# A change to a kernel

A Trainium2 kernel in raw Bass. Each change is traced through the code before it is run; then its result is given, and at the end why.

## The inputs

From the reference program:

~~~python
kernel_name = 'mk_metaformer_d1_conv_nhwc512_r4_4f874f'
~~~

The reference program's inputs, by name, type and shape:

~~~text
x: float32 [8, 16, 16, 128]
L0_conv_w_qkv: float32 [128, 384]
L0_conv_q_gamma: float32 [16]
L0_conv_q_beta: float32 [16]
L0_conv_k_gamma: float32 [16]
L0_conv_k_beta: float32 [16]
L0_ffn_gate_w: float32 [8, 128]
L0_ffn_gate_b: float32 [8]
L0_ffn_w1: float32 [8, 128, 512]
L0_ffn_b1: float32 [8, 512]
L0_ffn_w2: float32 [8, 512, 128]
L0_ffn_b2: float32 [8, 128]
~~~

## The kernel

This version passes the check below. Parts that the changes do not touch are left out, as marked.

~~~python
from contextlib import ExitStack
import numpy as np
import concourse.bass as bass
from concourse import mybir
F32 = mybir.dt.float32
F16 = mybir.dt.float16
BF16 = mybir.dt.bfloat16
I32 = mybir.dt.int32
U16 = mybir.dt.uint16
U32 = mybir.dt.uint32
ALU = mybir.AluOpType
ACT = mybir.ActivationFunctionType
AX = mybir.AxisListType.X
P = 128
HEADS, DH = 8, 16
# ... lines 16 to 23 stand in the diff
    T = B * N
    E, _, HID = w1.shape
    NT = T // P
    TPB = N // P
    HC = HID // P
    CAP = int(CAP_FACTOR * T / E)
    CHUNKS = [(c * P, min(P, CAP - c * P)) for c in range(-(-CAP // P))]
    NC = len(CHUNKS)
    LAST, HALF = NC - 1, P // 2
    assert CHUNKS[LAST][1] <= HALF and E % 2 == 0
    TE = NT * E
    ROW = C + 2 * E
    SPILL = (2 + E) * T
    MAJ = 32
    SUB = P // MAJ
# ... lines 39 to 47 stand in the diff
    QUARTERS = [(q * NT // 4, (q + 1) * NT // 4) for q in range(4)]
    X_PARTS = [(0, 1), (1, 2), (2, B // 2), (B // 2, B)]
    def part_of(b):
        return next(n for n, (_, end) in enumerate(X_PARTS) if b < end)
    assert C == P and TE == P and HEADS * DH == C
    x_d = x.rearrange("b l w c -> (b l w) c").rearrange("(t p) c -> p t c", p=P)
    out_rows = out.rearrange("b l w c -> (b l w) c")
    out_d = out_rows.rearrange("(t p) c -> p t c", p=P)
    table = nc.dram_tensor("table", [T, ROW], F32, kind="Internal").ap()
    table_d = table.rearrange("(t p) c -> p t c", p=P)
    parts = nc.dram_tensor("parts", [SPILL + (E // 2 + 1) * P, C], F32, kind="Internal").ap()
    parts_d = parts[0:2 * T, :].rearrange("(k t p) c -> p k t c", k=2, p=P)
    parts_flat = parts[0:2 * T, :].rearrange("(p t) c -> p (t c)", p=P)
    with ExitStack() as ctx:
        def sb(name, shape, dt=F32):
            return ctx.enter_context(nc.sbuf_tensor(name, shape, dt))
        def sem(name):
            return ctx.enter_context(nc.semaphore(name))
# ... lines 66 to 71 left out
        b2_sb = sb("b2_sb", [P, E, C])
        w1_sb = sb("w1_sb", [C, E, HID])
        w2_sb = sb("w2_sb", [P, E, HC, C])
        ident = sb("ident", [P, P])
        ones = sb("ones", [P, P])
        head_mask = sb("head_mask", [P, P])
        sqrt_first = sb("sqrt_first", [P, 1])
        head_mean = sb("head_mean", [P, P])
        upto = sb("upto", [P, P], BF16)
        warm_rhs = sb("warm_rhs", [P, 512], BF16)
# ... lines 82 to 88 stand in the diff
        token16 = sb("token16", [P, NT], F16)
        iota_maj = sb("iota_maj", [P, MAJ, NT], U16)
        iota_cm = sb("iota_cm", [P, CM, NT], U16)
# ... lines 92 to 98 stand in the diff
        eps = sb("eps", [P, 2])
        zero1 = sb("zero1", [P, 1])
        col_mean = sb("col_mean", [P, P])
        w_h = sb("w_h", [C, 3 * C])
        w_c = sb("w_c", [C, 3 * C])
        w_sum = sb("w_sum", [C, 2 * HEADS])
        q_rows = sb("q_rows", [1, 2, HEADS, DH])
        q_cols = sb("q_cols", [P, 2])
        kbeta_rows = sb("kbeta_rows", [P, HEADS, DH])
# ... lines 108 to 112 left out
        xT = sb("xT", [C, T])
        q_work = sb("q_work", [P, 2, T])
# ... lines 115 to 130 left out
        rows = sb("rows", [P, NT, ROW])
# ... lines 132 to 140 left out
        prob = sb("prob", [P, NT, E])
        g1 = sb("g1", [P, NT, E])
        g2 = sb("g2", [P, NT, E])
        g3 = sb("g3", [P, NT, E])
        g4 = sb("g4", [P, NT, E])
        s1 = sb("s1", [P, NT])
        s2 = sb("s2", [P, NT])
        s3 = sb("s3", [P, NT])
        s4 = sb("s4", [P, NT])
        s5 = sb("s5", [P, NT])
        choice = sb("choice", [P, NT, E])
# ... lines 152 to 166 stand in the diff
        fits = sb("fits", [P, E, NT])
        first_rows = sb("first_rows", [P, 1], U32)
        first_gather = w_h[:, 0:ROW]
        pos = sb("pos", [P, E, NT])
        slot = sb("slot", [P, E, NT], U16)
        maj = sb("maj", [P, E, NT], U16)
        cm = sb("cm", [P, E, NT], U16)
        oh_maj = sb("oh_maj", [P, E, MAJ, NT], F16)
        oh_cm = sb("oh_cm", [P, E, CM, NT], F16)
        oh_tok = sb("oh_tok", [P, E, CM, NT], F16)
        grid = [sb(f"grid{g}", [P, SUB, e1 - e0, NC], F16) for g, (e0, e1) in enumerate(GROUPS)]
# ... lines 178 to 182 left out
        xgT = sb("xgT", [C, 2, CAP])
        hid = sb("hid", [P, 2, HC, CAP])
# ... lines 185 to 192 left out
        banks = [ctx.enter_context(nc.psum_tensor(f"bank{i}", [P, 512], F32)) for i in range(8)]
        ps_T, ps_q, ps_kv, ps_d, ps_o, ps_T1, ps_qss, misc = banks
# ... lines 195 to 203 left out
        ps_cnt = banks[7]
        x_in = [sem(f"x_in{n}") for n in range(len(X_PARTS))]
        wqkv_in, vecs_in, gate_in, b_in, w1_in, w2_in = (sem(n) for n in (
            "wqkv_in", "vecs_in", "gate_in", "b_in", "w1_in", "w2_in"))
        pool_step, dve_step = sem("pool_step"), sem("dve_step")
        ident_ready, const_ready, warm_ready = sem("ident_ready"), sem("const_ready"), sem("warm_ready")
        wh_ready, wv_ready, wmean_done, wc_ready, vec_ready, gatec_ready = (
            sem("wh_ready"), sem("wv_ready"), sem("wmean_done"), sem("wc_ready"), sem("vec_ready"), sem("gatec_ready"))
        rows_ready = sem("rows_ready")
        cols_T, cols_ready, eps_ready = sem("cols_T"), sem("cols_ready"), sem("eps_ready")
        gate_T, b1T_done = sem("gate_T"), sem("b1T_done")
        var_ready, std_ready, rstd_ready = sem("var_ready"), sem("std_ready"), sem("rstd_ready")
        T_done, T_copied = sem("T_done"), sem("T_copied")
        q_done, q_copied, kv_done, kv_copied = sem("q_done"), sem("q_copied"), sem("kv_done"), sem("kv_copied")
        qss_done, kqvar_ready, kqstd_ready, kqrstd_ready, kn_ready = (
            sem("qss_done"), sem("kqvar_ready"), sem("kqstd_ready"), sem("kqrstd_ready"), sem("kn_ready"))
        d_done, dots_ready, o_done, o_used, x1_ready = (
            sem("d_done"), sem("dots_ready"), sem("o_done"), sem("o_used"), sem("x1_ready"))
        var2_ready, std2_ready, shift2_ready, x2_ready = (
            sem("var2_ready"), sem("std2_ready"), sem("shift2_ready"), sem("x2_ready"))
        T1_done, T1_copied, logit_done = sem("T1_done"), sem("T1_copied"), sem("logit_done")
        shifted_ready, exp_ready, routed_ready = sem("shifted_ready"), sem("exp_ready"), sem("routed_ready")
        compared, summed, member_ready, run_done = (
            sem("compared"), sem("summed"), sem("member_ready"), sem("run_done"))
        onehot_ready, grid_done, grid_ready, index_done, index_ready = (
            sem("onehot_ready"), sem("grid_done"), sem("grid_ready"), sem("index_done"), sem("index_ready"))
        pair_gathered = [sem(f"pair_gathered{g}") for g in range(E // 2)]
# ... lines 231 to 237 stand in the diff
        second_in = [sem(f"second_in{q}") for q in range(4)]
        summed_out, out_done = sem("summed_out"), sem("out_done")
        block = ctx.enter_context(nc.Block())
        def img(b):
            return slice(b * TPB, (b + 1) * TPB)
        def cols(b):
            return slice(b * N, (b + 1) * N)
        def xg_chunk(e, c):
            if c < LAST:
# ... lines 247 to 254 left out
        def index_at(e, c):
            e0, _ = group_of(e)
# ... lines 257 to 264 left out
        def _(sp):
            for n, (b0, b1_) in enumerate(X_PARTS):
# ... lines 267 to 270 left out
                if n == 1:
                    for k, v in enumerate((q_gamma, q_beta, k_gamma, k_beta)):
# ... lines 273 to 282 left out
            for n in range(4):
                sp.dma_start(parts_flat[:, n * 8 * C:(n + 1) * 8 * C], zeros[:, :]).then_inc(cleared, 16)
            sp.wait_ge(x2_ready, NT)
            sp.wait_ge(routed_ready, 2)
            sp.dma_start(table_d, rows[:, :, :]).then_inc(table_out, 16)
            sp.wait_ge(table_out, 16)
            sp.wait_ge(cleared, 64)
            sp.wait_ge(put_early, 16 * EARLY_PUTS)
            for q, (t0, t1) in enumerate(QUARTERS):
                sp.dma_start(first_part[:, t0:t1, :], parts_d[:, 0, t0:t1, :]).then_inc(first_in[q], 16)
            sp.wait_ge(put_last, 16 * NC)
            for q, (t0, t1) in enumerate(QUARTERS):
                sp.dma_start(second_part[:, t0:t1, :], parts_d[:, 1, t0:t1, :]).then_inc(second_in[q], 16)
            for q, (t0, t1) in enumerate(QUARTERS):
                sp.wait_ge(summed_out, q + 1)
                sp.dma_start(out_d[:, t0:t1, :], x1[:, t0:t1, :]).then_inc(out_done, 16)
            sp.wait_ge(out_done, 64)
        @block.gpsimd
        def _(pool):
            steps = [0]
            def link(ins):
                steps[0] += 1
                ins.then_inc(pool_step, 1)
                pool.wait_ge(pool_step, steps[0])
# ... lines 307 to 309 left out
            link(pool.memset(ident[:, :], 0.0))
            pool.affine_select(out=ident[:, :], in_=ident[:, :], compare_op=ALU.not_equal, fill=1.0,
                               base=0, pattern=[[-1, P]], channel_multiplier=1).then_inc(ident_ready, 1)
            pool.memset(col_mean[:, :], 1.0 / C)
            link(pool.memset(ones[:, :], 1.0))
            hm = head_mask[:, :].rearrange("p (h d) -> p h d", d=DH)
            link(pool.affine_select(out=hm, in_=ones[:, :].rearrange("p (h d) -> p h d", d=DH),
                                    compare_op=ALU.is_ge, fill=0.0, base=0,
                                    pattern=[[-DH, HEADS], [0, DH]], channel_multiplier=1))
# ... lines 319 to 342 stand in the diff
                pool.affine_select(out=own_block[:, :], in_=own_block[:, :], compare_op=ALU.is_ge, fill=0.0, base=MAJ - 1,
# ... lines 344 to 354 stand in the diff
                pool.wait_ge(kv_copied, 4 * b + 2)
                pool.wait_ge(kqrstd_ready, b + 1)
                link(pool.tensor_tensor(by_head(kn[:, img(b), :]), by_head(kv[:, img(b), 0:C]),
                                        kq_rstd[:, img(b), 0, :].unsqueeze(3).broadcast_to([P, TPB, HEADS, DH]), ALU.mult))
                pool.tensor_tensor(by_head(kn[:, img(b), :]), by_head(kn[:, img(b), :]),
                                   vecs[:, 2, :].unsqueeze(1).unsqueeze(1).broadcast_to([P, TPB, HEADS, DH]),
                                   ALU.mult).then_inc(kn_ready, 1)
            def residual(b):
                pool.wait_ge(o_used, b + 1)
                pool.tensor_tensor(x1[:, img(b), :], att[:, img(b), :], xb[:, img(b), :], ALU.add).then_inc(x1_ready, 1)
            pool.memset(zeros[:, :], 0.0).then_inc(zeros_ready, 1)
            pool.memset(y_tail[:, :, :], 0.0)
            pool.iota(tail_rows[:, :], [[P, TAILS]], base=SPILL, channel_multiplier=1)
            pool.iota(third_up[:, :], [[T, E]], base=3 * T, channel_multiplier=0, allow_small_or_imprecise_dtypes=True)
            pool.iota(spill_id[:, :, :], [[P, NT], [T, E]], base=2 * T, channel_multiplier=1,
                      allow_small_or_imprecise_dtypes=True)
            pool.wait_ge(vecs_in, 64)
            pool.tensor_copy(kbeta_rows[:, :, :],
                             vecs[:, 3, :].unsqueeze(1).broadcast_to([P, HEADS, DH])).then_inc(vec_ready, 1)
            for s in range(STEPS):
                if live(s - 3):
# ... lines 376 to 382 stand in the diff
                    pool.indirect_dma_start(
                        out=xg_chunk(e, c), out_offset=None, in_=table,
                        in_offset=bass.IndirectOffsetOnAxis(ap=index[:, index_at(e, c):index_at(e, c) + 1], axis=0)).then_inc(gathered[e], 16)
                else:
                    pool.indirect_dma_start(
# ... lines 388 to 401 stand in the diff
                    pool.wait_ge(cleared, 64)
                for c in range(LAST):
                    at = e % 2 * LAST + c
                    pool.wait_ge(y_ready, NC * e + c + 1)
                    pool.indirect_dma_start(
                        out=parts, out_offset=bass.IndirectOffsetOnAxis(
                            ap=xg_rows[:, e // 2, at, C + E + e:C + E + e + 1], axis=0),
                        in_=y[:, e, c, :], in_offset=None).then_inc(done, 16)
                if e % 2 == 1 or e == E - 2:
                    tail, _ = tail_of(e)
# ... lines 412 to 416 left out
            pool.wait_ge(table_out, 16)
            pool.indirect_dma_start(out=first_gather, out_offset=None, in_=table,
                                    in_offset=bass.IndirectOffsetOnAxis(ap=first_rows[:, 0:1], axis=0)
# ... lines 420 to 424 left out
            assert sum(GATHERS_AFTER) == len(order)
# ... lines 426 to 434 left out
        def _(act):
            def copy_xT(b):
                act.wait_ge(T_done, b + 1)
                act.activation(xT[:, cols(b)], ps_T[:, 0:N], ACT.Copy).then_inc(T_copied, 1)
# ... lines 439 to 444 left out
            act.activation(w_h[:, 2 * C:3 * C], wqkv[:, 2 * C:3 * C], ACT.Copy).then_inc(wv_ready, 1)
# ... lines 446 to 448 left out
            act.activation(q_rows[:, :, :, :], vecs[0:1, 0:2, :].unsqueeze(2).broadcast_to([1, 2, HEADS, DH]),
                           ACT.Copy).then_inc(rows_ready, 1)
            act.wait_ge(cols_T, 1)
            act.activation(q_cols[:, :], ps_small[:, 0:2], ACT.Copy).then_inc(cols_ready, 1)
            act.wait_ge(cols_ready, 1)
            for s in range(STEPS):
# ... lines 455 to 458 left out
                if live(s):
                    act.wait_ge(q_done, s + 1)
                    act.activation(qsqT[:, cols(s)], ps_q[:, 0:N], ACT.Square).then_inc(q_copied, 1)
                    act.activation(qT[:, cols(s)], ps_q[:, 0:N], ACT.Copy, scale=q_cols[:, 0:1]).then_inc(q_copied, 1)
# ... lines 463 to 466 left out
                if live(s):
                    src = ps_kv[:, :].rearrange("p (t c) -> p t c", t=TPB)
                    act.wait_ge(kv_done, s + 1)
                    act.activation(ksq[:, img(s), :], src[:, :, 0:C], ACT.Square).then_inc(kv_copied, 1)
                    act.activation(kv[:, img(s), 0:C], src[:, :, 0:C], ACT.Copy).then_inc(kv_copied, 1)
                    act.wait_ge(rstd_ready, s + 1)
                    for i in range(TPB):
                        t = s * TPB + i
                        act.activation(kv[:, t, C:2 * C], src[:, i, C:2 * C], ACT.Copy,
                                       scale=rstd[:, t:t + 1]).then_inc(kv_copied, 1)
                if live(s - 4):
                    act.wait_ge(T1_done, s - 3)
                    act.activation(x1T[:, cols(s - 4)], ps_T1[:, 0:N], ACT.Copy).then_inc(T1_copied, 1)
            act.wait_ge(var2_ready, 1)
            act.activation(std2[:, :], mv2[:, :, 1], ACT.Sqrt, bias=eps[:, 1:2]).then_inc(std2_ready, 1)
            act.wait_ge(shifted_ready, 1)
            act.activation(expd[:, :, :], shifted[:, :, :], ACT.Exp).then_inc(exp_ready, 1)
            act.wait_ge(shift2_ready, 1)
            for t in range(NT):
                act.activation(rows[:, t, 0:C], x1[:, t, :], ACT.Identity, bias=shift2[:, t:t + 1],
                               scale=rstd2[:, t:t + 1]).then_inc(x2_ready, 1)
# ... lines 488 to 493 stand in the diff
                if e == 1:
                    tokens_in(1)
                for c in range(HC):
                    act.wait_ge(h_done, HC * e + c + 1)
                    if e >= 2 and c == 0:
                        act.wait_ge(y_done, NC * (e - 1))
                    act.activation(hid[:, e % 2, c, :], ps_h[c][:, 0:CAP], ACT.Gelu,
                                   bias=b1T[:, e * HC + c:e * HC + c + 1]).then_inc(h_ready, 1)
        @block.vector
        def _(dve):
            steps = [0]
            def link(ins):
                steps[0] += 1
                ins.then_inc(dve_step, 1)
                dve.wait_ge(dve_step, steps[0])
# ... lines 509 to 516 left out
            def stats_rest(b):
                dve.wait_ge(var_ready, b + 1)
                dve.tensor_scalar(eps_var[:, img(b)], mv[:, img(b), 1], LN_C_EPS, LN_H_EPS, ALU.add, ALU.mult)
# ... lines 520 to 524 left out
            link(dve.tensor_reduce(w_sum[:, :], wv, AX, ALU.add))
            dve.scalar_tensor_tensor(w_h[:, 0:2 * C].rearrange("p (h d) -> p h d", d=DH),
                                     w_sum[:, :].unsqueeze(2).broadcast_to([C, 2 * HEADS, DH]), -1.0 / DH, wv,
                                     ALU.mult, ALU.add).then_inc(wh_ready, 1)
# ... lines 529 to 532 left out
            dve.tensor_tensor(w_c[:, :], w_h[:, :], ps_T1[:, 0:3 * C], ALU.subtract).then_inc(wc_ready, 1)
# ... lines 534 to 536 left out
            for s in range(STEPS):
                if live(s - 1):
                    b = s - 1
                    token_part = eps_var[:, img(b)].unsqueeze(2).broadcast_to([P, TPB, HEADS])
                    dve.wait_ge(kv_copied, 4 * b + 1)
                    link(dve.tensor_reduce(kss[:, img(b), :], ksq[:, img(b), :].rearrange("p t (h d) -> p t h d", d=DH),
                                           AX, ALU.add))
                    dve.scalar_tensor_tensor(kq_var[:, img(b), 0, :], kss[:, img(b), :], 1.0 / DH, token_part,
                                             ALU.mult, ALU.add)
                    dve.wait_ge(qss_done, b + 1)
                    dve.scalar_tensor_tensor(kq_var[:, img(b), 1, :],
                                             ps_qss[:, 0:TPB * HEADS].rearrange("p (t h) -> p t h", h=HEADS), 1.0 / DH,
                                             token_part, ALU.mult, ALU.add).then_inc(kqvar_ready, 1)
                if s == 1:
                    dve.wait_ge(gate_in, 32)
                    link(dve.tensor_reduce(gate_sum[:, :], gate_rows[:, :], AX, ALU.add))
                    dve.scalar_tensor_tensor(gate_c[:, :], gate_sum[:, :].broadcast_to([E, C]), -1.0 / C, gate_rows[:, :],
                                             ALU.mult, ALU.add).then_inc(gatec_ready, 1)
# ... lines 555 to 557 left out
                if live(s - 3):
# ... lines 559 to 561 left out
                    dve.tensor_tensor(att[:, img(b), :].rearrange("p t (h d) -> p t h d", d=DH),
                                      ps_o[:, 0:TPB * P].rearrange("p (t h d) -> p t h d", h=HEADS, d=DH),
                                      kq_rstd[:, img(b), 1, :].unsqueeze(3).broadcast_to([P, TPB, HEADS, DH]), ALU.mult)
                    dve.tensor_tensor(xb[:, img(b), :], x_sb[:, img(b), :],
                                      ps_o[:, TPB * P:TPB * P + P].unsqueeze(1).broadcast_to([P, TPB, P]),
                                      ALU.add).then_inc(o_used, 1)
# ... lines 568 to 570 left out
                if live(s - 2):
                    b = s - 2
                    dve.wait_ge(d_done, b + 1)
                    dve.tensor_tensor(dots[:, b, :], ps_d[:, 0:P], head_mean[:, :], ALU.mult).then_inc(dots_ready, 1)
# ... lines 575 to 590 left out
            def per_tile(s):
                return s[:, :].unsqueeze(2).broadcast_to([P, NT, E])
            dve.wait_ge(logit_done, B)
            link(dve.tensor_tensor(logit[:, :, :], ps_logit.rearrange("p (t e) -> p t e", e=E), per_tile(rstd2), ALU.mult))
            link(dve.tensor_tensor(logit[:, :, :], logit[:, :, :],
                                   gate_bias[:, :].unsqueeze(1).broadcast_to([P, NT, E]), ALU.add))
            link(dve.tensor_reduce(s1[:, :], logit[:, :, :], AX, ALU.max))
            dve.tensor_tensor(shifted[:, :, :], logit[:, :, :], per_tile(s1), ALU.subtract).then_inc(shifted_ready, 1)
            dve.scalar_tensor_tensor(shift2[:, :], mv2[:, :, 0], -1.0, rstd2[:, :], ALU.mult, ALU.mult).then_inc(shift2_ready, 1)
            dve.wait_ge(exp_ready, 1)
            dve.scalar_tensor_tensor(g1[:, :, :], expd[:, :, :], 1.0, expd[:, :, :], ALU.is_lt, ALU.mult)
            link(dve.tensor_scalar(g2[:, :, :], expd[:, :, :], 1.0, None, ALU.is_ge))
            dve.tensor_reduce(s2[:, :], g1[:, :, :], AX, ALU.max)
            link(dve.tensor_reduce(s3[:, :], g2[:, :, :], AX, ALU.add))
            link(dve.scalar_tensor_tensor(s4[:, :], s3[:, :], TOPK - 0.5, s2[:, :], ALU.is_ge, ALU.max))
# ... lines 606 to 612 stand in the diff
            dve.tensor_tensor(g1[:, :, :], expd[:, :, :], per_tile(s4), ALU.is_gt)
            link(dve.tensor_tensor(g3[:, :, :], g3[:, :, :], per_tile(s5), ALU.add))
# ... lines 615 to 665 stand in the diff
                                   ALU.mult, ALU.add).then_inc(member_ready, 1)
            link(dve.tensor_scalar(last_equal[:, :, :], member[:, 1], -FAR, None, ALU.mult))
            dve.wait_ge(run_done, 1)
            run = ps_run.rearrange("p (k e t) -> p k e t", k=2, e=E)
            dve.scalar_tensor_tensor(fits[:, :, :], run[:, 1], float(CAP), last_equal[:, :, :], ALU.is_le, ALU.mult)
            link(dve.tensor_scalar(pos[:, :, :], run[:, 1], float(CAP), FAR - 1.0, ALU.min, ALU.add))
            link(dve.tensor_tensor(pos[:, :, :], pos[:, :, :], run[:, 0], ALU.add))
# ... lines 673 to 678 stand in the diff
                link(dve.tensor_tensor(oh_cm[:, e0:e1, :, t0:t1],
                                       cm[:, e0:e1, t0:t1].unsqueeze(2).broadcast_to([P, m, CM, n]),
                                       iota_cm[:, :, t0:t1].unsqueeze(1).broadcast_to([P, m, CM, n]), ALU.is_equal))
                dve.tensor_tensor(oh_tok[:, e0:e1, :, t0:t1].rearrange("p e n t -> p (e n) t"),
                                  oh_cm[:, e0:e1, :, t0:t1].rearrange("p e n t -> p (e n) t"),
                                  token16[:, t0:t1].unsqueeze(1).broadcast_to([P, m * CM, n]), ALU.mult)
            def onehot_maj(g, t0=0, t1=NT):
                e0, e1 = GROUPS[g]
                m, n = e1 - e0, t1 - t0
                dve.tensor_tensor(oh_maj[:, e0:e1, :, t0:t1],
                                  maj[:, e0:e1, t0:t1].unsqueeze(2).broadcast_to([P, m, MAJ, n]),
                                  iota_maj[:, :, t0:t1].unsqueeze(1).broadcast_to([P, m, MAJ, n]),
                                  ALU.is_equal).then_inc(onehot_ready, 1)
            def copy_grid(g):
                e0, e1 = GROUPS[g]
                m = e1 - e0
                rows_of = slice(0, MAJ * m)
                dve.wait_ge(grid_done, g + 1)
                dve.tensor_tensor(grid[g][rows_of, :, :, :],
                                  ps_grids[g][rows_of, 0:CM * m].rearrange("p (e c b) -> p b e c", b=SUB, c=NC),
                                  own_block[rows_of, 0:m].unsqueeze(1).unsqueeze(3).broadcast_to([MAJ * m, SUB, m, NC]),
                                  ALU.mult).then_inc(grid_ready, 1)
# ... lines 701 to 708 left out
            def tokens_in(e):
# ... lines 710 to 712 left out
                dve.tensor_copy(xgT[:, e % 2, :], ps_x[:, 0:CAP]).then_inc(xgT_ready, 1)
            def weigh_bias(e):
                at, last = e % 2 * HALF, CHUNKS[LAST][1]
                tail = slice(at, at + last)
# ... lines 717 to 721 left out
                dve.tensor_copy(tail_rows[to:to + last, slot_of:slot_of + 1],
                                xg_rows[tail, e // 2, 2 * LAST, C + E + e:C + E + e + 1])
                dve.tensor_tensor(wb2[:, e % 2, 0:LAST, :], b2_sb[:, e, :].unsqueeze(1).broadcast_to([P, LAST, C]),
                                  xg[:, e // 2, mine, C + e:C + e + 1].broadcast_to([P, LAST, C]), ALU.mult)
                link(dve.tensor_scalar(wb2[tail, e % 2, LAST, :], b2_sb[tail, e, :], xg[tail, e // 2, 2 * LAST, C + e:C + e + 1],
                                       None, ALU.mult))
            def tokens_out(e):
                for c, (_, n) in enumerate(CHUNKS):
# ... lines 730 to 734 left out
                    dve.scalar_tensor_tensor(target, ps_ys[(NC * e + c) % 2][own, 0:C],
                                             xg_chunk(e, c)[:, C + e:C + e + 1], wb2[own, e % 2, c, :],
                                             ALU.mult, ALU.add).then_inc(y_ready, 1)
# ... lines 738 to 761 left out
            for q, (t0, t1) in enumerate(QUARTERS):
                dve.wait_ge(first_in[q], 16)
                ins = dve.tensor_tensor(x1[:, t0:t1, :], x1[:, t0:t1, :], first_part[:, t0:t1, :], ALU.add)
            link(ins)
            for q, (t0, t1) in enumerate(QUARTERS):
                dve.wait_ge(second_in[q], 16)
                dve.tensor_tensor(x1[:, t0:t1, :], x1[:, t0:t1, :], second_part[:, t0:t1, :],
                                  ALU.add).then_inc(summed_out, 1)
        @block.tensor
        def _(pe):
            def keep_warm(bank, times, width=512):
                for _ in range(times):
                    pe.matmul(bank[:, 0:width], warm_rhs[:, 0:P], warm_rhs[:, 0:width], start=True, stop=True)
# ... lines 775 to 783 left out
            def project(b):
# ... lines 785 to 792 left out
                for i in range(TPB):
                    t = b * TPB + i
                    ins = pe.matmul(ps_kv[:, i * 2 * C:(i + 1) * 2 * C], xT[:, t * P:(t + 1) * P],
                                    w_c[:, C:3 * C], start=True, stop=True)
                ins.then_inc(kv_done, 1)
            def sum_q(b):
                pe.wait_ge(q_copied, 2 * b + 1)
                if b == 0:
                    pe.wait_ge(const_ready, 1)
# ... lines 802 to 822 left out
            def attend(b):
# ... lines 824 to 831 left out
                pe.matmul(ps_o[:, TPB * P:TPB * P + P], q_cols[:, 1:2].broadcast_to([P, P]), dots[:, b, :],
# ... lines 833 to 848 left out
            keep_warm(ps_d, 4)
            transpose_x(0)
            keep_warm(ps_d, 3)
            pe.wait_ge(wv_ready, 1)
            pe.wait_ge(wh_ready, 1)
            pe.wait_ge(const_ready, 1)
# ... lines 855 to 860 left out
            keep_warm(ps_d, 2)
# ... lines 862 to 871 left out
                    correlate(s - 2)
                if s == 2:
                    pe.wait_ge(gatec_ready, 1)
                    pe.wait_ge(cols_ready, 1)
                    pe.transpose(ps_small[:, 8:8 + E], gate_c[:, :], ident[0:E, 0:E]).then_inc(gate_T, 1)
                if live(s - 4):
                    transpose_x1(s - 4)
                if live(s - 5):
                    gate(s - 5)
# ... lines 881 to 899 stand in the diff
            keep_warm(ps_kv, 1)
            pe.wait_ge(member_ready, 2)
            pe.matmul(ps_run, ones16[:, :], members[:, :, :, :].rearrange("p k e t -> p (k e t)"), start=False, stop=False)
            pe.matmul(gt.rearrange("p (e t) -> p e t", e=E), minus16[:, :], all_gt, start=False, stop=False)
            pe.matmul(eq.rearrange("p (e t) -> p e t", e=E), ones16[:, :], all_gt, start=False, stop=True).then_inc(run_done, 1)
            keep_warm(ps_kv, 10)
            def find_tokens(g, t0=0, t1=NT):
                e0, e1 = GROUPS[g]
                pe.wait_ge(onehot_ready, g + 2 if g else 1 + t0 // (NT // 2))
# ... lines 909 to 911 left out
                for t in range(t0, t1):
                    ins = pe.matmul(ps_grids[g][0:MAJ * m, 0:CM * m], majors[:, :, t], minors[:, :, t],
                                    start=(t == 0), stop=(t == NT - 1))
                if t1 == NT:
                    ins.then_inc(grid_done, 1)
            def spread_tokens(g):
# ... lines 918 to 921 left out
                for b in range(SUB):
                    ins = pe.matmul(ps_indexes[g][:, 0:n], spread[0:MAJ * m, b, :],
                                    grid[g][0:MAJ * m, b, :, :].rearrange("p e c -> p (e c)"),
                                    start=(b == 0), stop=(b == SUB - 1))
                ins.then_inc(index_done, 1)
                for odd in range(2):
                    half = slice(odd * HALF, (odd + 1) * HALF)
                    for b in range(SUB // 2):
                        ins = pe.matmul(ps_tails[g][half, 0:m // 2], spread[0:MAJ * m, b, 0:HALF],
                                        grid[g][0:MAJ * m, b, odd::2, LAST], start=(b == 0), stop=(b == SUB // 2 - 1))
                ins.then_inc(index_done, 1)
            def tokens_in(e):
# ... lines 934 to 937 left out
                for c, (at, n) in enumerate(CHUNKS):
# ... lines 939 to 942 left out
            def up_chunk(e, c):
                if e >= 1:
                    pe.wait_ge(h_ready, HC * (e - 1) + c + 1)
                pe.matmul(ps_h[c][:, 0:CAP], w1_sb[:, e, c * P:(c + 1) * P], xgT[:, e % 2, :],
# ... lines 947 to 999 left out
~~~

## The check

Each version is built for the chip and then run in the instruction-level simulator with its race detector on. The run must end, and the outputs must be finite and agree with the reference within bounds. A version can fail by a data race, a semaphore race, a deadlock, NaN or inf, wrong values, a read of memory that it has not written, or a refusal by the build. The simulator fills memory that was never written with NaN and refuses most reads of bytes that still belong to an earlier tile. The race detector takes semaphore waits and drains, with what follows from them, as order. Queue order serves between TensorE's matmuls and transposes, except in the row-tile case below; on another engine it does not order a compute instruction's write after an earlier compute instruction's read, whatever the distance. It also counts as data races, when nothing orders them, two engines on one PSUM bank and 32-partition quadrant, reads included; two matmuls from different row tiles of one tiling mode into one bank and quadrant; and two Pool instructions in which different Q7 cores both read or both write the same 16 partitions, the cores being counted from each operand's start partition. A wait on an engine's compute instruction covers its earlier compute instructions. Most reads of SBUF or PSUM bytes last written under another tensor's name are refused, padding included.

## Change 1, to the kernel above

~~~diff
--- before.py
+++ after.py
@@ -16,8 +16,7 @@
 TOPK = 2
 CAP_FACTOR = 1.2
 LN_C_EPS, LN_H_EPS, LN_T_EPS = 1e-6, 1e-5, 1e-5
-UPPER_DIGITS = (4, 4, 3, 3)
-LOWER_DIGITS = (3, 3, 3, 3, 4)
+HALF_BITS, DIGIT_BITS = 15, 3
 def build(nc, x, w_qkv, q_gamma, q_beta, k_gamma, k_beta, gate_w, gate_b, w1, b1, w2, b2, out):
     B, L, W, C = x.shape
     N = L * W
@@ -39,9 +38,10 @@
     CM = NC * SUB
     GROUPS = ((0, 2), (2, 4), (4, 8))
     PER_PAIR = 2 * NC + 1
-    ROUNDS = [(half, sum(ds[i + 1:]), d) for half, ds in enumerate((UPPER_DIGITS, LOWER_DIGITS)) for i, d in enumerate(ds)]
+    PER_HALF = HALF_BITS // DIGIT_BITS
+    ROUNDS = [(half, HALF_BITS - DIGIT_BITS * (i + 1)) for half in range(2) for i in range(PER_HALF)]
     NR = len(ROUNDS)
-    CAND = 2 ** max(d for _, _, d in ROUNDS) - 1
+    CAND = 2 ** DIGIT_BITS - 1
     FAR = 4096.0
     CUTS = (0, 3 * NT // 8, 3 * NT // 4, NT)
     GATHERS_AFTER = (10, 3, 4, 3)
@@ -82,7 +82,6 @@
         ones16 = sb("ones16", [P, P], BF16)
         minus16 = sb("minus16", [P, P], BF16)
         minus_far = sb("minus_far", [P, P], BF16)
-        token_id = sb("token_id", [P, NT])
         spill_id = sb("spill_id", [P, NT, E])
         third_up = sb("third_up", [P, E])
         zeros = sb("zeros", [P, 8 * C])
@@ -92,7 +91,8 @@
         fold64 = sb("fold64", [P, P // 2])
         fold32 = sb("fold32", [P, MAJ])
         own_block = sb("own_block", [P, P // MAJ])
-        digits = sb("digits", [P, CAND, E])
+        steps_of = sb("steps_of", [P, NR, CAND, E])
+        first_cand = sb("first_cand", [P, 3, CAND, E], U16)
         tile_run = sb("tile_run", [P, 2, E, NT])
         expert_run = sb("expert_run", [P, TE])
         spread = sb("spread", [P, SUB, P], F16)
@@ -152,15 +152,15 @@
         rows_index = rows[:, :, C + E:ROW].bitcast(U32)
         upper = sb("upper", [P, NT, E], U16)
         lower = sb("lower", [P, NT, E], U16)
-        below_all = sb("below_all", [P, NT, E], U16)
-        same_upper = sb("same_upper", [P, NT, E], U16)
+        top16 = sb("top16", [P, NT, E], U16)
+        bit15 = sb("bit15", [P, NT, E], U16)
+        lower1 = sb("lower1", [P, NT, E], U16)
+        above = sb("above", [P, NT, E])
         keys = sb("keys", [P, NT, E], U16)
         cand = sb("cand", [P, 2, CAND, E], U16)
+        cand_full = sb("cand_full", [P, 2, CAND, E], U16)
         hits = sb("hits", [P, 2, CAND, NT, E], BF16)
         best = sb("best", [P, NR + 2, CAND + 1, E])
-        thr_upper = sb("thr_upper", [P, E], I32)
-        thr_lower = sb("thr_lower", [P, E], I32)
-        thr = sb("thr", [P, E], I32)
         member = sb("member", [P, 2, E, NT], BF16)
         members = sb("members", [P, 2, E, NT], BF16)
         last_equal = sb("last_equal", [P, E, NT])
@@ -231,7 +231,8 @@
         gathered = [sem(f"gathered{e}") for e in range(E)]
         xgT_done, xgT_ready, h_done, h_ready, y_done, y_ready = (
             sem("xgT_done"), sem("xgT_ready"), sem("h_done"), sem("h_ready"), sem("y_done"), sem("y_ready"))
-        table_out, cleared, chosen = sem("table_out"), sem("cleared"), sem("chosen")
+        table_out, cleared, weights_ready = sem("table_out"), sem("cleared"), sem("weights_ready")
+        search_const, count_const, slot_const = sem("search_const"), sem("count_const"), sem("slot_const")
         pool_started = sem("pool_started")
         zeros_ready, put_early, put_last = sem("zeros_ready"), sem("put_early"), sem("put_last")
         first_in = [sem(f"first_in{q}") for q in range(4)]
@@ -319,24 +320,38 @@
             link(pool.affine_select(out=hm, in_=hm, compare_op=ALU.is_ge, fill=0.0, base=DH - 1,
                                     pattern=[[DH, HEADS], [0, DH]], channel_multiplier=-1))
             pool.tensor_scalar(head_mean[:, :], head_mask[:, :], 1.0 / N, None, ALU.mult).then_inc(const_ready, 1)
-            def late_constants():
+            def search_constants():
+                pool.memset(ones16[:, :], 1.0)
+                pool.memset(minus16[:, :], -1.0)
+                pool.memset(best[:, :, 0, :], 0.0)
+                link(pool.memset(expert_run[:, :], 1.0))
+                pool.memset(expert_run[:, :].rearrange("p (t e) -> p t e", e=E)[:, :, 0:1], 0.0)
+                pool.memset(best[:, PER_HALF + 1, 0, :], 1.0)
+                for r, (half, shift) in enumerate(ROUNDS):
+                    unit = 2 ** shift if half or shift == 0 else 2 ** (shift - 1)
+                    ins = pool.iota(steps_of[:, r, :, :], [[unit, CAND], [0, E]], base=unit, channel_multiplier=0,
+                                    allow_small_or_imprecise_dtypes=True)
+                for k, (unit, base) in enumerate(((2 ** (HALF_BITS - DIGIT_BITS - 1), 0), (2 ** (HALF_BITS - DIGIT_BITS), 0),
+                                                  (2 ** (HALF_BITS - DIGIT_BITS), 1))):
+                    ins = pool.iota(first_cand[:, k, :, :], [[unit, CAND], [0, E]], base=unit + base, channel_multiplier=0,
+                                    allow_small_or_imprecise_dtypes=True)
+                ins.then_inc(search_const, 1)
+            def count_constants():
                 link(pool.memset(upto[:, :], 0.0))
                 pool.affine_select(out=upto[:, :], in_=upto[:, :], compare_op=ALU.is_ge, fill=-1.0,
                                    base=0, pattern=[[1, P]], channel_multiplier=-1)
-                pool.memset(ones16[:, :], 1.0)
-                pool.memset(minus16[:, :], -1.0)
-                pool.iota(first_rows[:, :], [[0, 1]], base=0, channel_multiplier=1)
                 link(pool.memset(minus_far[:, :], 0.0))
                 pool.affine_select(out=minus_far[:, :], in_=minus_far[:, :], compare_op=ALU.not_equal, fill=-FAR,
                                    base=0, pattern=[[-1, P]], channel_multiplier=1)
-                pool.memset(tile_run[:, :, :, :], 1.0)
-                pool.memset(best[:, :, 0, :], 0.0)
-                pool.memset(expert_run[:, :], 1.0)
-                pool.iota(digits[:, :, :], [[1, CAND], [0, E]], base=1, channel_multiplier=0, allow_small_or_imprecise_dtypes=True)
-                pool.iota(token_id[:, :], [[P, NT]], base=0, channel_multiplier=1, allow_small_or_imprecise_dtypes=True)
+                link(pool.memset(tile_run[:, :, :, :], 1.0))
+                pool.memset(tile_run[:, :, :, 0:1], 0.0).then_inc(count_const, 1)
+            def slot_constants():
+                pool.iota(first_rows[:, :], [[0, 1]], base=0, channel_multiplier=1)
                 pool.iota(token16[:, :], [[P, NT]], base=0, channel_multiplier=1, allow_small_or_imprecise_dtypes=True)
-                pool.iota(iota_maj[:, :, :], [[1, MAJ], [0, NT]], base=0, channel_multiplier=0, allow_small_or_imprecise_dtypes=True)
                 pool.iota(iota_cm[:, :, :], [[1, CM], [0, NT]], base=0, channel_multiplier=0, allow_small_or_imprecise_dtypes=True)
+                pool.iota(iota_maj[:, :, :], [[1, MAJ], [0, NT]], base=0, channel_multiplier=0,
+                          allow_small_or_imprecise_dtypes=True).then_inc(slot_const, 1)
+            def fold_constants():
                 pool.memset(spread[:, :, :], 0.0)
                 link(pool.affine_select(out=own_block[:, :], in_=ones[:, 0:P // MAJ], compare_op=ALU.is_ge, fill=0.0, base=0,
                                         pattern=[[-MAJ, P // MAJ]], channel_multiplier=1))
@@ -344,11 +359,10 @@
                                    pattern=[[MAJ, P // MAJ]], channel_multiplier=-1)
                 link(pool.tensor_tensor(fold64[:, :], ident[:, 0:P // 2], ident[:, P // 2:P], ALU.add))
                 link(pool.tensor_tensor(fold32[:, :], fold64[:, 0:MAJ], fold64[:, MAJ:2 * MAJ], ALU.add))
-                pool.memset(tile_run[:, :, :, 0:1], 0.0)
-                pool.memset(expert_run[:, :].rearrange("p (t e) -> p t e", e=E)[:, :, 0:1], 0.0)
                 for b in range(SUB):
                     ins = pool.tensor_copy(spread[:, b, b * MAJ:(b + 1) * MAJ], fold32[:, :])
-                ins.then_inc(const_ready, 1)
+                ins.then_inc(slot_const, 1)
+            constants_at = {4: search_constants, 5: count_constants, 6: slot_constants, 7: fold_constants}
             def scale_k(b):
                 def by_head(a):
                     return a.rearrange("p t (h d) -> p t h d", d=DH)
@@ -376,7 +390,8 @@
                     residual(s - 3)
                 if live(s - 1):
                     scale_k(s - 1)
-            late_constants()
+                if s in constants_at:
+                    constants_at[s]()
             def gather(e, c):
                 pool.wait_ge(index_ready, 2 * GROUPS.index(group_of(e)) + (1 if c < LAST else 2))
                 if c < LAST:
@@ -388,14 +403,6 @@
                         out=xg[:, e // 2, 2 * LAST, :], out_offset=None, in_=table,
                         in_offset=bass.IndirectOffsetOnAxis(ap=index[:, tail_index_at(e):tail_index_at(e) + 1], axis=0)
                     ).then_inc(pair_gathered[e // 2], 16)
-            pool.wait_ge(chosen, 1)
-            pool.tensor_copy(rows[:, :, C:C + E], g3[:, :, :]).then_inc(routed_ready, 1)
-            link(pool.tensor_scalar(choice[:, :, :], choice[:, :, :], float(T), None, ALU.mult))
-            link(pool.tensor_tensor(choice[:, :, :], choice[:, :, :],
-                                    third_up[:, :].unsqueeze(1).broadcast_to([P, NT, E]), ALU.subtract))
-            link(pool.tensor_tensor(choice[:, :, :], choice[:, :, :], g4[:, :, :], ALU.mult))
-            link(pool.tensor_tensor(choice[:, :, :], choice[:, :, :], spill_id[:, :, :], ALU.add))
-            pool.tensor_copy(rows_index, choice[:, :, :]).then_inc(routed_ready, 1)
             def put(e):
                 done = put_last if e == E - 1 else put_early
                 if e == 0:
@@ -488,6 +495,8 @@
             def tokens_in(e):
                 act.wait_ge(xgT_done, e + 1)
                 act.activation(xgT[:, e % 2, :], ps_x[:, 0:CAP], ACT.Copy).then_inc(xgT_ready, 1)
+            act.wait_ge(weights_ready, 1)
+            act.activation(rows[:, :, C:C + E], g3[:, :, :], ACT.Copy).then_inc(routed_ready, 1)
             act.activation(gelu_first[:, :], eps[:, 0:1], ACT.Gelu)
             tokens_in(0)
             for e in range(E):
@@ -606,7 +615,7 @@
             link(dve.tensor_tensor(g2[:, :, :], expd[:, :, :], per_tile(s4), ALU.is_equal))
             dve.tensor_scalar(s5[:, :], s3[:, :], TOPK - 0.5, None, ALU.is_lt)
             dve.tensor_reduce(s1[:, :], expd[:, :, :], AX, ALU.add)
-            dve.wait_ge(const_ready, 2)
+            dve.wait_ge(search_const, 1)
             link(dve.tensor_tensor_scan(g3[:, :, :].rearrange("p t e -> p (t e)"), expert_run[:, :],
                                         g2[:, :, :].rearrange("p t e -> p (t e)"), 0.0, ALU.mult, ALU.add))
             dve.reciprocal(s2[:, :], s1[:, :])
@@ -615,51 +624,70 @@
             dve.tensor_tensor(prob[:, :, :], expd[:, :, :], per_tile(s2), ALU.mult)
             link(dve.scalar_tensor_tensor(g4[:, :, :], g3[:, :, :], float(TOPK), g2[:, :, :], ALU.is_le, ALU.mult))
             link(dve.tensor_tensor(g4[:, :, :], g4[:, :, :], g1[:, :, :], ALU.add))
-            link(dve.tensor_tensor(g3[:, :, :], g4[:, :, :], prob[:, :, :], ALU.mult))
+            dve.tensor_tensor(g3[:, :, :], g4[:, :, :], prob[:, :, :], ALU.mult).then_inc(weights_ready, 1)
+            dve.wait_ge(weights_ready, 1)
             bits = g3[:, :, :].rearrange("p t e -> p (t e)").bitcast(U16).rearrange("p (t e h) -> p t e h", e=E, h=2)
-            link(dve.tensor_copy(upper[:, :, :], bits[:, :, :, 1]))
-            for r, (half, shift, d) in enumerate(ROUNDS):
-                n = 2 ** d - 1
-                found = best[:, r + half, 0, :]
-                if (half, r) == (1, len(UPPER_DIGITS)):
-                    upper_found = best[:, r, 0, :].unsqueeze(1).broadcast_to([P, NT, E])
-                    dve.tensor_tensor(below_all[:, :, :], upper[:, :, :], upper_found, ALU.is_gt)
-                    link(dve.tensor_tensor(same_upper[:, :, :], upper[:, :, :], upper_found, ALU.is_equal))
-                    dve.tensor_copy(thr_upper[:, :], best[:, r, 0, :])
-                    link(dve.tensor_tensor(same_upper[:, :, :], same_upper[:, :, :], lower[:, :, :], ALU.mult))
-                    dve.scalar_tensor_tensor(keys[:, :, :], below_all[:, :, :], float(2 ** 16 - 1), same_upper[:, :, :],
-                                             ALU.mult, ALU.max)
-                    dve.tensor_scalar(thr_upper[:, :], thr_upper[:, :], 16, None, ALU.logical_shift_left)
-                link(dve.scalar_tensor_tensor(cand[:, r % 2, 0:n, :], digits[:, 0:n, :], float(2 ** shift),
-                                              found.unsqueeze(1).broadcast_to([P, n, E]), ALU.mult, ALU.add))
-                source = keys if half else upper
-                for t0, t1 in zip(CUTS, CUTS[1:]):
-                    dve.tensor_tensor(hits[:, r % 2, 0:n, t0:t1, :],
-                                      source[:, t0:t1, :].unsqueeze(1).broadcast_to([P, n, t1 - t0, E]),
-                                      cand[:, r % 2, 0:n, :].unsqueeze(2).broadcast_to([P, n, t1 - t0, E]),
-                                      ALU.is_ge).then_inc(compared, 1)
+            link(dve.tensor_copy(top16[:, :, :], bits[:, :, :, 1]))
+            def beside_counts(r):
                 if r == 0:
-                    dve.tensor_copy(lower[:, :, :], bits[:, :, :, 0])
+                    dve.tensor_scalar(bit15[:, :, :], bits[:, :, :, 0], float(2 ** HALF_BITS), None, ALU.is_ge)
+                if 1 <= r < PER_HALF - 1:
+                    dve.tensor_scalar(cand_full[:, r % 2, :, :], cand[:, r % 2, :, :], 2.0, None, ALU.mult)
                 if r == 1:
+                    dve.tensor_scalar(lower[:, :, :], bits[:, :, :, 0], 2 ** HALF_BITS - 1, None, ALU.bitwise_and)
+                if r == 2:
+                    dve.tensor_scalar(lower1[:, :, :], lower[:, :, :], 1.0, None, ALU.add)
+                if r == 3:
+                    dve.scalar_tensor_tensor(upper[:, :, :], top16[:, :, :], 2.0, bit15[:, :, :], ALU.mult, ALU.add)
+                if r == 4:
                     dve.tensor_tensor_scan(choice[:, :, :].rearrange("p t e -> p (t e)"), expert_run[:, :],
-                                           g4[:, :, :].rearrange("p t e -> p (t e)"), 0.0, ALU.mult,
-                                           ALU.add).then_inc(chosen, 1)
-                if r == 2:
+                                           g4[:, :, :].rearrange("p t e -> p (t e)"), 0.0, ALU.mult, ALU.add)
+                if r == 5:
+                    dve.scalar_tensor_tensor(choice[:, :, :], choice[:, :, :], float(T),
+                                             third_up[:, :].unsqueeze(1).broadcast_to([P, NT, E]), ALU.mult, ALU.subtract)
+                if r == 6:
+                    dve.tensor_tensor(choice[:, :, :], choice[:, :, :], g4[:, :, :], ALU.mult)
+                if r == 7:
+                    dve.tensor_tensor(rows_index, choice[:, :, :], spill_id[:, :, :], ALU.add).then_inc(routed_ready, 1)
+                if r == 8:
                     dve.wait_ge(b1T_done, 1)
                     dve.tensor_copy(b1T[:, :], ps_T[:, 0:E * HC])
+            for r, (half, shift) in enumerate(ROUNDS):
+                found = best[:, r + half, 0, :]
+                first, last = r % PER_HALF == 0, shift == 0
+                if half and first:
+                    upper_found = best[:, r, 0, :].unsqueeze(1).broadcast_to([P, NT, E])
+                    link(dve.tensor_tensor(above[:, :, :], upper[:, :, :], upper_found, ALU.subtract))
+                    link(dve.scalar_tensor_tensor(above[:, :, :], above[:, :, :], float(2 ** HALF_BITS), lower1[:, :, :],
+                                                  ALU.mult, ALU.add))
+                    link(dve.tensor_scalar(keys[:, :, :], above[:, :, :], 0.0, float(2 ** 16 - 1), ALU.max, ALU.min))
+                if half:
+                    compare, source = (first_cand[:, 2] if first else cand[:, r % 2]), keys
+                    weigh = compare
+                else:
+                    compare, source = (first_cand[:, 0] if first else cand[:, r % 2]), (upper if last else top16)
+                    weigh = first_cand[:, 1] if first else compare if last else cand_full[:, r % 2]
+                if not first:
+                    link(dve.scalar_tensor_tensor(compare, found.unsqueeze(1).broadcast_to([P, CAND, E]), 1.0 if half or last else 0.5,
+                                                  steps_of[:, r, :, :], ALU.mult, ALU.add))
+                for t0, t1 in zip(CUTS, CUTS[1:]):
+                    dve.tensor_tensor(hits[:, r % 2, :, t0:t1, :],
+                                      source[:, t0:t1, :].unsqueeze(1).broadcast_to([P, CAND, t1 - t0, E]),
+                                      compare.unsqueeze(2).broadcast_to([P, CAND, t1 - t0, E]),
+                                      ALU.is_ge).then_inc(compared, 1)
+                beside_counts(r)
                 dve.wait_ge(summed, r + 1)
-                link(dve.scalar_tensor_tensor(best[:, r + half, 1:1 + n, :],
-                                              ps_cnt[:, 0:n * E].rearrange("p (n e) -> p n e", e=E), CAP - 0.5,
-                                              cand[:, r % 2, 0:n, :], ALU.is_ge, ALU.mult))
-                link(dve.tensor_reduce(best[:, r + half + 1, 0, :], best[:, r + half, 0:1 + n, :].rearrange("p n e -> p e n"),
+                link(dve.scalar_tensor_tensor(best[:, r + half, 1:1 + CAND, :],
+                                              ps_cnt[:, 0:CAND * E].rearrange("p (n e) -> p n e", e=E), CAP - 0.5,
+                                              weigh, ALU.is_ge, ALU.mult))
+                link(dve.tensor_reduce(best[:, r + half + 1, 0, :], best[:, r + half, :, :].rearrange("p n e -> p e n"),
                                        AX, ALU.max))
-            link(dve.tensor_copy(thr_lower[:, :], best[:, NR + 1, 0, :]))
-            link(dve.tensor_tensor(thr[:, :], thr_lower[:, :], thr_upper[:, :], ALU.bitwise_or))
-            weight = g3[:, :, :].rearrange("p t e -> p e t")
-            threshold = thr[:, :].bitcast(F32).unsqueeze(2).broadcast_to([P, E, NT])
+            weight = keys[:, :, :].rearrange("p t e -> p e t")
+            threshold = best[:, NR + 1, 0, :].unsqueeze(2).broadcast_to([P, E, NT])
             dve.tensor_tensor(member[:, 0], weight, threshold, ALU.is_gt)
             dve.tensor_tensor(member[:, 1], weight, threshold, ALU.is_equal).then_inc(member_ready, 1)
             dve.wait_ge(member_ready, 1)
+            dve.wait_ge(count_const, 1)
             dve.tensor_tensor_scan(members[:, :, :, :].rearrange("p k e t -> p (k e t)"),
                                    tile_run[:, :, :, :].rearrange("p k e t -> p (k e t)"),
                                    member[:, :, :, :].rearrange("p k e t -> p (k e t)"), 0.0,
@@ -673,6 +701,7 @@
             link(dve.tensor_tensor(slot[:, :, :], pos[:, :, :], fits[:, :, :], ALU.add))
             dve.tensor_scalar(cm[:, :, :], slot[:, :, :], MAJ.bit_length() - 1, None, ALU.logical_shift_right)
             link(dve.tensor_scalar(maj[:, :, :], slot[:, :, :], MAJ - 1, None, ALU.bitwise_and))
+            dve.wait_ge(slot_const, 2)
             def onehot_tok(g, t0=0, t1=NT):
                 e0, e1 = GROUPS[g]
                 m, n = e1 - e0, t1 - t0
@@ -881,19 +910,19 @@
             pe.wait_ge(b_in, 32)
             pe.transpose(ps_T[:, 0:E * HC], b1_rows[:, :], ident[0:E * HC, 0:E * HC]).then_inc(b1T_done, 1)
             keep_warm(ps_kv, 20)
-            pe.wait_ge(const_ready, 2)
-            for r, (_, _, d) in enumerate(ROUNDS):
-                n = 2 ** d - 1
+            pe.wait_ge(search_const, 1)
+            for r in range(NR):
                 for part, (t0, t1) in enumerate(zip(CUTS, CUTS[1:])):
                     pe.wait_ge(compared, (len(CUTS) - 1) * r + part + 1)
                     for t in range(t0, t1):
-                        ins = pe.matmul(ps_cnt[:, 0:n * E], ones16[:, :], hits[:, r % 2, 0:n, t, :],
+                        ins = pe.matmul(ps_cnt[:, 0:CAND * E], ones16[:, :], hits[:, r % 2, :, t, :],
                                         start=(t == 0), stop=(t == NT - 1))
                 ins.then_inc(summed, 1)
-                keep_warm(ps_kv, 6, 2 * P)
+                keep_warm(ps_kv, 3)
             keep_warm(ps_kv, 6)
             gt, eq = (ps_run[:, k * TE:(k + 1) * TE] for k in range(2))
             all_gt = members[:, 0, :, NT - 1].unsqueeze(2).broadcast_to([P, E, NT])
+            pe.wait_ge(count_const, 1)
             pe.wait_ge(member_ready, 1)
             pe.matmul(ps_run, upto[:, :], member[:, :, :, :].rearrange("p k e t -> p (k e t)"), start=True, stop=False)
             pe.matmul(gt, minus_far[:, :], member[:, 0, :, :].rearrange("p e t -> p (e t)"), start=False, stop=False)
~~~

### Trace

1. Hunks in order.
- The digit tables become HALF_BITS=15 and DIGIT_BITS=3. PER_HALF=5, NR=10, CAND=7, with shifts 12, 9, 6, 3, 0 in each half.
- token_id, digits, below_all, same_upper and thr* go. steps_of, first_cand, top16, bit15, lower1, above and cand_full come.
- Semaphore chosen goes. weights_ready, search_const, count_const and slot_const come.
- The Pool constants split over steps 4 to 7.
- The Pool routing block goes. The weight copy moves to ACT and the row index to DVE.
- The DVE search is rewritten, with beside_counts(r) between the compares and the wait on summed.
- PE gets new waits, n becomes CAND, and the warm matmuls are 3 of width 512.

2. Do the constants all run? TE == P with E=8 (PE transposes 8 experts, GROUPS ends at 8) gives NT=16 and T=2048. ps_kv holds 2C·TPB ≤ 512 columns, so TPB is at most 2 and B at least 8. STEPS must reach past live(s-5), so steps 4 to 7 all occur. The definition of STEPS itself is left out.

3. Semaphore totals. search_const reaches 1, count_const 1, and slot_const 1 (iota_maj) + 1 (spread). DVE waits `slot_const, 2`, the full total. const_ready now reaches 1, and its printed waits ask for 1. routed_ready gets 1 from ACT and 1 from DVE, and SP waits for 2, which needs both. No printed wait is starved.

4. Pool writes over the same bytes. `best[:, :, 0, :]` is zeroed before `link(pool.memset(expert_run...))`. The writes of 0.0 into expert_run and 1.0 into `best[:, 6, 0, :]` follow that link. upto is selected after its own link, minus_far likewise, and tile_run's second memset follows a link. The spread memset precedes several links before the copies. All are ordered.

5. Cross-engine reads of constants. DVE waits `search_const, 1` before the scan. This covers expert_run, best, steps_of, first_cand, and the earlier third_up and spill_id. PE waits search_const for ones16 and count_const for upto and minus_far. DVE waits count_const for tile_run. own_block, the iotas and token16 are under slot_const 2. PE reads spread after grid values that DVE produced past that wait.

6. Arithmetic of the upper half. A weight near 1.0 has top16=16256 and upper=32512, under 2^15. Round 0 compares top16 with 2048k and weighs 4096k. Round 1 has unit 256, compare = found/2 + 256k, and cand_full twice that. Round 3 has unit 4. Round 4 has unit 1 and uses upper directly. Testing top16 ≥ c is the same as upper ≥ 2c for even candidates, so this is right.

7. Lower half. Round 5 reads best[:,5,0]. The key is (upper-found)·32768 + lower + 1, clamped to 0..65535. Equal upper gives 1..32768, greater gives at least 32769, and less gives at most 0. Differences of ±1 are exact in fp32. Row 6 slot 0 is 1.0 and candidates are 4096k+1. The last round r=9 writes row 11 = NR+1, which the threshold reads. best has 12 rows and every element reduced was written. The results match the old threshold order.

8. Row indices. choice is scanned at r=4, scaled and reduced by third_up at 5, masked at 6, and added to spill_id at 7 into rows_index. Each read comes a round later, past linked instructions. It is the same formula as the Pool block. The ACT copy writes other columns of rows and waits weights_ready for g3, which nothing rewrites afterwards.

9. hits and ps_cnt. hits[r%2] is rewritten at r after summed reached r, hence after PE finished r-2. PE overwrites ps_cnt only after the next `compared`, issued after the linked read of ps_cnt. This holds at r=5 too. The PSUM bank is not shared at one time.

10. Side work on DVE. bit15 (r=0) and top16 are read at r=3, lower (r=1) at r=2, lower1 (r=2) at r=5, and upper (r=3) by the compares of r=4. Every one of those gaps contains the `link` on best.

11. Now cand_full. At r=1 the DVE order is: link(cand), three hits with compared 4, 5, 6, `dve.tensor_scalar(cand_full[:, r % 2, :, :], ...)`, the lower instruction, `dve.wait_ge(summed, r + 1)`, then best reading `weigh` = cand_full[:, 1]. Does the wait order the write before the read? summed reaches 2 once PE has seen compared 6, and compared 6 sits on the third hits instruction, issued before cand_full. Neither cand_full nor lower increments anything. So summed says nothing about cand_full, and the first increment that covers it is the link on best itself, the reader.

12. Does queue order help? The Trainium skill's VectorE page says the DRAIN does not make a same-engine read after write safe. It also says one intervening DVE op removed the stale read in measurement. Here exactly one op stands between: lower at r=1, lower1 at r=2, upper at r=3. On silicon the values may well be right. The check, however, takes waits and drains as order, and no explicit drain or covering wait is printed. Same gap at r=2 and r=3; r=0, r=4 and the lower half weigh first_cand or a linked cand.

13. Remaining legality. bitwise_and has U16 input and output with an integer immediate. The best instruction has only ps_cnt in PSUM. CAND falls from 15 to 7, so hits shrinks by 4096 bytes and offsets steps_of's 2240. Space is no concern.

14. Weighing. Counts, arithmetic and cross-engine order hold. The one hole is cand_full, written and then read on DVE with only a wait on PE's count of earlier compares between them. It is first met at r=1. The forecast is a data race there, with some doubt because the intervening instruction may count as sufficient order for a read after a write.

Verdict before the run: it fails with a data race (chance of passing: 42 in 100).

### Result

The version failed with a data race.

~~~text
RaceCondition: Single-core race (core 0)
READ(cand_full) without proper synchronization with prior op WRITE(cand_full) which is DVE instruction #177, but this READ is only synchronized with DVE instructions through #176.
Prior Instruction I-951 : DVE TensorScalarPtr out=[dt.uint16@cand_full_set+56:[[112, 128], [1, 56]]] in=[dt.uint16@cand_set+56:[[112, 128], [1, 56]], 2] op0=AluOpType.mult reverse0=False op1=AluOpType.bypass reverse1=False apply_transpose=False is_tensor_scalar_addr=False is_scalar_tensor_tensor=False is_tensor_tensor_scan=False negate_second_output=False 
Current Instruction I-954 : DVE TensorScalarPtr wait:S[summed]>=2 out=[dt.float32@best_set+72:[[768, 128], [1, 56]]] in=[dt.float32@bank7_set:[[512, 128], [1, 56]], 306.5, dt.uint16@cand_full_set+56:[[112, 128], [1, 56]]] op0=AluOpType.is_ge reverse0=False op1=AluOpType.mult reverse1=False apply_transpose=False is_tensor_scalar_addr=False is_scalar_tensor_tensor=True is_tensor_tensor_scan=False negate_second_output=False  update:S[dve_step]++1
~~~

## Trying a fix

Step 11 found this: #177, I-951, writes `cand_full` at offset +56, slot 1, for r=1; I-954 reads it after `summed` >= 2, ordered only through #176, the third compare. The unlinked `dve.tensor_scalar` needs its own completion wait, which also serves r=2 and r=3.

~~~diff
--- before.py
+++ after.py
@@ -633,5 +633,5 @@
                     dve.tensor_scalar(bit15[:, :, :], bits[:, :, :, 0], float(2 ** HALF_BITS), None, ALU.is_ge)
                 if 1 <= r < PER_HALF - 1:
-                    dve.tensor_scalar(cand_full[:, r % 2, :, :], cand[:, r % 2, :, :], 2.0, None, ALU.mult)
+                    link(dve.tensor_scalar(cand_full[:, r % 2, :, :], cand[:, r % 2, :, :], 2.0, None, ALU.mult))
                 if r == 1:
                     dve.tensor_scalar(lower[:, :, :], bits[:, :, :, 0], 2 ** HALF_BITS - 1, None, ALU.bitwise_and)
~~~

Each `cand_full` write now raises `dve_step` and is waited for before the read in `best`, in all three rounds. The `link` counter adapts, and PE never waits on `dve_step`, so no cycle arises. The other results of `beside_counts` are first read after a linked `best` instruction. Values and space stay as they were. What remains is a fault in later code or in a left-out line that this race hid, such as a stale wait on `const_ready`. Chance of passing: 88 in 100.

The patched version passed the check.

The run confirms that the patched version passes, though it was not run on a chip. The `link` cures the fault with a real wait on the writer itself. It gives up only the overlap of that write with `lower`, `lower1` or `upper`. Linking those three instructions instead would also cover the earlier write, since a wait on an engine's compute instruction covers its earlier compute instructions. The feared wait on `const_ready` rested on left-out lines, and none showed. The try's sentence on the other results of `beside_counts` is too broad: SP reads `rows_index` after `routed_ready`, which that write itself raises, and no linked `best` instruction need come first.

## Why change 1 failed

By the check's text, only waits and drains, with what follows from them, order a DVE read after a DVE write, and a wait covers only what was issued up to the increment it counts. Before the change the `best` instruction weighed by `cand` itself, whose write was linked; the separate, doubled copy had no such wait.

On a chip the case is open. The VectorE page says the DRAIN does not make a same-engine read after write safe, yet reports that one intervening DVE op removed the stale read. Here one op intervenes (`lower`, `lower1` or `upper`), and the wait on PE's count adds time. Not run on a chip.

The trace in hindsight. The forecast was right, and step 11 decided it. Step 14 left some doubt whether the intervening op might count as order; the result settles that for the checker, not for silicon.

Step 10 left `cand_full` for step 11. Recounted, the sizes in step 13 hold: `hits` shrinks by 2·8·16·8·2 = 4096 bytes and `steps_of` takes 10·7·8·4 = 2240. The thresholds and shifts of steps 6 and 7 also hold.

Step 2 leaned on the left-out definition of `STEPS`, and step 3 spoke only of printed waits. The patched version, which ran to its end and passed, bears both out for this check.

To carry over. When a side instruction on an engine other than TensorE is placed after the increments that another engine's answer depends on, check that a wait or an explicit drain covers that instruction itself before a later instruction of the same engine reads or overwrites its output; the returning semaphore covers only what was issued up to the increment it grew from.
